# A change to a kernel

A Trainium2 kernel in Tile. Each change is traced through the code before it is run; then its result is given, and at the end why.

## The inputs

From the reference program:

~~~python
kernel_name = 'mk_sandwich_d1_jaxref_r4_7a4c79'
_drawn_inputs = setup_inputs
def setup_inputs(seed: int=0):
    np.random.seed(seed)
    _w = jnp.asarray
    def _L0_attn_setup():
        import jax, jax.numpy as jnp
        import numpy as np
        B, N, D = (8, 256, 256)
        H = 16
        HD = D // H
        key = jax.random.key(seed)
        ks = jax.random.split(key, 5)
        s = 0.02
        return {'x': jax.random.normal(ks[0], (B, N, D), dtype=jnp.float32), 'w_attn': jax.random.normal(ks[1], (D, 3 * D), dtype=jnp.float32) * s, 'b_attn': jnp.zeros((3 * D,), dtype=jnp.float32), 'w_proj': jax.random.normal(ks[2], (D, D), dtype=jnp.float32) * s, 'b_proj': jnp.zeros((D,), dtype=jnp.float32)}
    _L0_attn_in = _L0_attn_setup()
    def _L0_ffn_setup():
        import jax, jax.numpy as jnp
        import numpy as np
        D_IN, D_HID = (256, 1024)
        def _ternary(key, shape):
            return jax.random.randint(key, shape, -1, 2).astype(jnp.float32)
        def _tlin(x, w, s):
            return jnp.einsum('bsi,oi->bso', x, w) * s
        key = jax.random.key(seed)
        ks = jax.random.split(key, 12)
        inv = lambda fan: 1.0 / np.sqrt(fan).astype(np.float32)
        return {'x': jax.random.normal(ks[0], (4, 512, D_IN), dtype=jnp.float32), 'w1_w': _ternary(ks[1], (D_HID, D_IN)), 'w1_s': jax.random.uniform(ks[2], (D_HID,), dtype=jnp.float32) * inv(D_IN), 'w2_w': _ternary(ks[3], (D_HID, D_IN)), 'w2_s': jax.random.uniform(ks[4], (D_HID,), dtype=jnp.float32) * inv(D_IN), 'h1_w': _ternary(ks[5], (D_HID, D_HID)), 'h1_s': jax.random.uniform(ks[6], (D_HID,), dtype=jnp.float32) * inv(D_HID), 'h2_w': _ternary(ks[7], (D_HID, D_HID)), 'h2_s': jax.random.uniform(ks[8], (D_HID,), dtype=jnp.float32) * inv(D_HID), 'w3_w': _ternary(ks[9], (D_IN, D_HID)), 'w3_s': jax.random.uniform(ks[10], (D_IN,), dtype=jnp.float32) * inv(D_HID)}
    _L0_ffn_in = _L0_ffn_setup()
    _d = {'L0_attn_x': _L0_attn_in['x'], 'L0_attn_w_attn': _L0_attn_in['w_attn'], 'L0_attn_b_attn': _L0_attn_in['b_attn'], 'L0_attn_w_proj': _L0_attn_in['w_proj'], 'L0_attn_b_proj': _L0_attn_in['b_proj'], 'L0_ffn_w1_w': _L0_ffn_in['w1_w'], 'L0_ffn_w1_s': _L0_ffn_in['w1_s'], 'L0_ffn_w2_w': _L0_ffn_in['w2_w'], 'L0_ffn_w2_s': _L0_ffn_in['w2_s'], 'L0_ffn_h1_w': _L0_ffn_in['h1_w'], 'L0_ffn_h1_s': _L0_ffn_in['h1_s'], 'L0_ffn_h2_w': _L0_ffn_in['h2_w'], 'L0_ffn_h2_s': _L0_ffn_in['h2_s'], 'L0_ffn_w3_w': _L0_ffn_in['w3_w'], 'L0_ffn_w3_s': _L0_ffn_in['w3_s']}
    _x0 = _d['L0_attn_x']
    _d['L0_attn_x'] = jax.random.normal(jax.random.fold_in(jax.random.key(seed), 1), (1, 4096, 256), dtype=_x0.dtype)
    del _x0
    return _d
def setup_inputs(seed=0):
    import zlib
    import numpy as np
    out = dict(_drawn_inputs(seed))
    spreads = {'L0_attn_b_attn': (0.0, 0.1), 'L0_attn_b_proj': (0.0, 0.1)}
    factors = {}
    for name, (base, spread) in spreads.items():
        noise = np.random.default_rng([zlib.crc32(name.encode()), seed]).standard_normal(out[name].shape)
        drawn = base * np.exp(spread * noise) if base else spread * noise
        out[name] = jnp.asarray(drawn.astype(out[name].dtype))
    for name, factor in factors.items():
        out[name] = (out[name] * factor).astype(out[name].dtype)
    return out
~~~

## The kernel

This version passes the check below. Parts that the changes do not touch are left out, as marked.

~~~python
from collections import deque
from contextlib import ExitStack
from itertools import chain, cycle
import concourse.bass as bass
import concourse.tile as tile
from concourse import mybir
from concourse._compat import with_exitstack
from concourse.masks import make_identity
F32 = mybir.dt.float32
F32R = mybir.dt.float32r
AF = mybir.ActivationFunctionType
ALU = mybir.AluOpType
AX = mybir.AxisListType
PSUM = bass.MemoryType.PSUM
P = 128
QB = 512
NT = QB // P
# ... lines 18 to 23 stand in the diff
class Background:
    BESIDE, PE, ACT, HEAD = "beside", "pe", "act", "head"
# ... lines 26 to 31 stand in the diff
            self.beside()
            done = next(gen, False)
        return done
    def add(self, name, gen, size, products=0):
        self.work.append([name, gen, size, True, products])
    def run(self, job):
        job[2] = max(job[2] - 1, 0)
        job[4] -= job[3] == self.PE
        job[3] = self.piece(job[1])
        if job[3] is False:
            self.work.remove(job)
        return job[3] is not False
    def step(self):
        while self.work:
            if self.run(self.work[0]):
                return
    def pace(self, left):
        for _ in range(-(-sum(size for _, _, size, *_ in self.work) // left)):
            self.step()
    def beat(self, slack, places):
        crowded = sum(job[4] for job in self.work) > places
        acts = min(slack + 1, 3) if slack else int(crowded)
        clear = True
        for job in list(self.work):
            if job[3] == self.ACT:
                while acts and job[3] == self.ACT:
                    acts -= 1
                    self.run(job)
            elif job[3] == self.PE:
# ... lines 61 to 66 stand in the diff
    def finish(self, name=None):
        while self.work and (name is None or any(w[0] == name for w in self.work)):
            self.step()
@with_exitstack
def sandwich_kernel(
    ctx: ExitStack,
# ... lines 73 to 89 left out
):
    nc = tc.nc
    S, D = x.shape
    F = w1.shape[1]
    H = 16
    HD = D // H
    HW = 32
    VW = HD + 1
    G = H // 4
    NB = S // QB
    DC = D // P
    FC = F // P
    SCALE = HD ** -0.5
    const = ctx.enter_context(tc.tile_pool(name="const", bufs=1))
    lent = []
    xpool = ctx.enter_context(tc.tile_pool(name="xpool", bufs=3))
    scratch = ctx.enter_context(
        tc.tile_pool(name="scratch", bufs=1, space=bass.MemoryType.DRAM)
    )
    stat = ctx.enter_context(tc.tile_pool(name="stat", bufs=3))
    def rows(src, j):
        return src[j * QB : (j + 1) * QB, :].rearrange("(t p) d -> p t d", p=P)
# ... lines 112 to 114 left out
        return t
    x1 = [
        scratch.tile([QB, D], F32, tag=f"x1_{j}", name=f"x1_{j}") for j in range(NB)
# ... lines 118 to 130 stand in the diff
        for key, src in sources.items()
    }
    ident = const.tile([P, P], F32, tag="ident", name="ident")
    make_identity(nc, ident)
    nc.vector.tensor_reduce(
        other, ident.rearrange("p (h e) -> p e h", e=HW)[:, HD, :], AX.X, ALU.add
    )
    nc.vector.tensor_scalar(other, other, -1.0, 1.0, ALU.mult, ALU.add)
    neghalf = const.tile([P, NT], F32, tag="neghalf", name="neghalf")
# ... lines 140 to 177 left out
    pieces = ctx.enter_context(tc.tile_pool(name="pieces", bufs=1))
    def piece(tag, name, dtype=F32):
        return pieces.tile([P, QB], dtype, tag=tag, name=name)
# ... lines 181 to 186 left out
    for key, at in (("h1", 0), ("h2", FC)):
# ... lines 188 to 197 left out
    PREP, PROJECT, NORM = 26, 28, 12
    def project(j, room):
        last = j == NB - 1
# ... lines 201 to 203 left out
        heads = weighed[j].rearrange("g (h e) n -> (g h) e n", e=HW)
        nc.sync.dma_start(out=sums, in_=heads[:, HD, :].rearrange("h (a n) -> h a n", a=8))
        for _ in range(5 if 1 < j < NB - 1 else 3):
# ... lines 207 to 219 left out
        for _ in range(4):
# ... lines 221 to 228 left out
        for half in range(0, NT, 2):
# ... lines 230 to 259 left out
        if not last:
            for t in range(NT):
# ... lines 262 to 264 left out
                yield Background.ACT if t < NT - 1 else True
        rstd = (layernorm_rstd if last else rstd_of)(mv)
        for t in range(NT):
            (normalize if last else shift_and_scale)(
                y[:, t, :], y[:, t, :], mv, rstd, t, nc.gpsimd
            )
            nc.gpsimd.tensor_tensor(y[:, t, :], y[:, t, :], xj[:, t, :], ALU.add)
# ... lines 272 to 291 stand in the diff
            for _ in range(3):
                yield True
        else:
            xb[j] = early
        xj = xb[j]
        mv = stat.tile([P, NT, 2], F32, tag="mv", name=f"mvf_{j}")
        for t in range(NT):
            layernorm_stats(xj[:, t, :], mv, t)
            yield True
        rstd = layernorm_rstd(mv)
        xh = room.tokens(j)
        for t in range(NT):
            normalize(xh[:, t, :], xj[:, t, :], mv, rstd, t)
# ... lines 305 to 311 stand in the diff
                    pts[c][:, t * P : (t + 1) * P], xh[:, t, c * P : (c + 1) * P], ident
                )
        done(pts)
        yield True
    ALL_ENGINES = {
        mybir.EngineType.PE,
# ... lines 318 to 330 left out
    def attention(shared):
        xT0, W = [], {}
        if not shared:
            xb.clear()
            xb.update({j: load_block(j) for j in range(2)})
        with ExitStack() as actx:
            aw = actx.enter_context(tc.tile_pool(name="aw", bufs=1))
            kv = actx.enter_context(tc.tile_pool(name="kv", bufs=1))
            wk2 = actx.enter_context(tc.tile_pool(name="wk2", bufs=2))
# ... lines 340 to 357 stand in the diff
                    return [wk1.tile([P, DC, QB], F32, tag=t, name=f"{t}o_{j}") for t in ("o", "T")]
                def tokens(self, j):
                    return wk1.tile([P, NT, D], F32, tag="y", name=f"y_{j}")
            wqk = [piece(f"wqk{d}", f"wqk{d}") for d in range(DC)]
            for d in range(DC):
# ... lines 363 to 395 left out
                )
                return ones, identr, mask
            ones, identr, mask = (None,) * 3 if shared else constants()
# ... lines 399 to 405 stand in the diff
                for j in range(NB)
# ... lines 407 to 413 stand in the diff
                        ps,
                        lhsT=wqk[d][:, i * D + c * P : i * D + (c + 1) * P],
                        rhs=xTs[j][:, d, :],
                        start=(d == 0),
                        stop=(d == DC - 1),
# ... lines 419 to 447 left out
            def queries(j, g):
                qT[j, g] = [
                    load_rows(f"q{pr}", f"q{pr}_{j}_{g}", "q", j, 4 * g + 2 * pr) for pr in range(2)
                ]
            chunks = [(n, c) for n in range(G * NB) for c in range(n // G + 1)]
            RING = 2 * NB
            kT, asked = {}, [0]
            def keys(n, c):
                for pr in range(2):
                    kT[n, c, pr] = load_rows(
                        f"k{asked[0] % RING}_{pr}", f"k{n}_{c}_{pr}", "k", c, 4 * (n % G) + 2 * pr
# ... lines 459 to 465 stand in the diff
                        return
                    keys(*chunks[asked[0]])
                    if n >= 2 * G:
                        return
            xTs = {}
            def prep(j, engine=nc.gpsimd):
# ... lines 472 to 476 left out
                ahead = j < 2
# ... lines 478 to 506 left out
                lent.append(True)
                nc.scalar.copy(xT, ps)
                yield Background.PE
                for s in "kq":
                    for c in range(DC):
# ... lines 512 to 518 stand in the diff
                            nc.tensor.matmul(
                                ps[:, t, :],
                                lhsT=xT[:, c, (half + t) * P : (half + t + 1) * P],
                                rhs=wv[:, c, :],
                                start=(c == 0),
                                stop=(c == DC - 1),
                            )
                    lent.append(True)
                    nc.scalar.copy(
                        v_heads[:, half : half + 2, :, 0:HD],
                        ps.rearrange("p t (h d) -> p t h d", d=HD),
# ... lines 530 to 542 stand in the diff
                    mx = stat.tile([P, 4, NB], F32, tag="mx", name=f"mx_{j}_{g}_{t}")
                    for c in range(j + 1):
# ... lines 545 to 551 stand in the diff
                    self.diagonal = c == j
                def products(self):
                    j, g, t, c, pr = self.at
                    n = self.n
                    for i, ps in enumerate(self.ps.values()):
                        r = slice(i * P // 2, (i + 1) * P // 2)
                        nc.tensor.matmul(
                            ps[:, 0:n],
                            lhsT=qT[j, g][pr][r, t * P : (t + 1) * P],
                            rhs=kT[G * j + g, c, pr][r, 0:n],
                            start=True,
                            stop=True,
                        )
                def finish(self, hold=False):
                    j, g, t, c, pr = self.at
                    n = self.n
                    heads = list(self.ps.items())
                    if hold:
                        h, ps = heads.pop(0)
                        held = const.tile(
                            [P, QB], F32, tag=f"xT0{'hl'[c % 2]}", name=f"held_{j}_{g}_{t}_{c}"
# ... lines 573 to 580 stand in the diff
                                held[:, 0:n],
                                held[:, 0:n],
                                -3.0e38,
# ... lines 584 to 586 left out
                                accum_out=self.mx[:, h, c : c + 1],
# ... lines 588 to 606 left out
                    neg, mcol = self.neg, self.mcol
# ... lines 608 to 612 left out
                    high = stat.tile([P, NT, 4], F32R, tag="high", name=f"high_{j}_{g}")
                    nc.vector.tensor_copy(high, neg)
                    col = mcol.rearrange("p t (i pr e) -> p t pr i e", i=2, pr=2)
                    by_pair = [a.rearrange("p t (pr i) -> p t pr i", pr=2) for a in (neg, high)]
# ... lines 617 to 653 stand in the diff
                        nc.tensor.matmul(
                            ps[:, t * P : (t + 1) * P],
                            lhsT=self.mcol[:, t, :],
# ... lines 657 to 664 left out
            class ScoreUnit:
                def __init__(self, j, g, kt, pr, alone=False):
                    self.at = j, g, kt, pr
                    c, tt = divmod(kt, NT)
                    self.k = kT[G * j + g, c, pr][:, tt * P : (tt + 1) * P]
                    self.diagonal = c == j
                    self.q0 = tt * P if self.diagonal else 0
                    name = f"s_{j}_{g}_{kt}_{pr}"
                    if alone:
                        self.ps = [bank(f"{name}_{i}") for i in range(2)]
                    else:
                        both = ps_s.tile([P, 2, QB], F32, tag="s", name=name)
                        self.ps = [both[:, i, :] for i in range(2)]
                    self.sources = [p[:, None, :] for p in self.ps] if alone else [both]
                def products(self):
                    j, g, kt, pr = self.at
                    for m in range(1 if shared else 2):
                        for i in range(2):
                            r = slice(i * P // 2, (i + 1) * P // 2)
                            nc.tensor.matmul(
                                self.ps[i][:, self.q0 :],
                                lhsT=ones[pr][r, :] if m else self.k[r, :],
                                rhs=(mT[j, g] if m else qT[j, g][pr])[r, self.q0 :],
# ... lines 688 to 693 stand in the diff
                    e = ep.tile([P, 2, QB], F32, tag="e", name=f"e_{j}_{g}_{kt}_{pr}")
                    at = 0
                    for ps in self.sources:
                        n = ps.shape[1]
                        nc.scalar.activation(
# ... lines 699 to 705 stand in the diff
                        at = e[:, :, q0 : q0 + P]
                        nc.gpsimd.affine_select(
                            out=at,
                            in_=at,
                            compare_op=ALU.is_ge,
                            fill=0.0,
                            base=0,
                            pattern=[[0, 2], [1, P]],
                            channel_multiplier=-1,
                        )
                    return e
# ... lines 717 to 723 stand in the diff
                    if not self.queue or self.queue[0][0] > now:
# ... lines 725 to 730 stand in the diff
                        o = (4 * g + h) * VW
                        nc.tensor.matmul(
# ... lines 733 to 760 stand in the diff
            def halve_weights():
                places = [
                    (key, (slice(c * P, (c + 1) * P), slice(o, o + PW)))
                    for key, src in sources.items()
                    for c in range(src.shape[0] // P)
                    for o in range(0, src.shape[1], PW)
# ... lines 767 to 777 left out
                for n, (key, at) in enumerate(places):
# ... lines 779 to 783 left out
                    hi = wk2.tile([P, PW], F32R, tag="wh", name="wh")
                    nc.gpsimd.tensor_copy(hi, w)
                    nc.gpsimd.tensor_tensor(w, w, hi, ALU.subtract)
                    nc.gpsimd.tensor_scalar(w, w, 0.0, None, ALU.is_equal)
                    nc.gpsimd.tensor_tensor(fit, fit, w, ALU.mult)
# ... lines 789 to 803 stand in the diff
            def first_features(pts):
                xT0.extend(
                    const.tile([P, DC, QB], F32R, tag=f"xT0{p}", name=f"xT0{p}") for p in "hl"
                )
                for c in range(DC):
                    hi, lo = (t[:, c, :] for t in xT0)
                    nc.scalar.copy(hi, pts[c])
                    nc.vector.tensor_tensor(lo, pts[c], hi, ALU.subtract)
            items = [(j, g) for j in range(NB) for g in range(G)]
            count = [NT * (j + 1) for j, g in items]
            first = [sum(count[:n]) for n in range(len(items) + 1)]
            stream = (pair for item in items for pair in maxima(*item))
            rows_due = deque()
            def issue(unit, **how):
# ... lines 818 to 824 stand in the diff
                    rows_due.popleft()[1].to_rows()
            ahead, begun_pair, item = [], [], (0, 0)
            def unit_beside():
                j, g = item
                if not begun_pair and 1 <= j < NB - 1 and g < G - 1 and len(ahead) < NT:
                    begun_pair.extend(next(stream))
                    ahead.append(1)
                if begun_pair:
                    issue(MaxUnit(*begun_pair.pop(0)))
            values = Values()
            alone = cycle((False, False, True))
            issued = now = 0
# ... lines 837 to 845 left out
            nc.vector.tensor_tensor(bp, bp, ps, ALU.add)
            for j in range(2):
                work = prep(j, (nc.vector, nc.gpsimd)[j])
                while bg.piece(work) is not False:
                    pass
                if j == 0:
# ... lines 852 to 929 stand in the diff
            f1 = fctx.enter_context(tc.tile_pool(name="f1", bufs=1))
            f2 = fctx.enter_context(tc.tile_pool(name="f2", bufs=2))
            hp = fctx.enter_context(tc.tile_pool(name="hp", bufs=2 if halves else 3))
            ps_f = fctx.enter_context(tc.tile_pool(name="ps_f", bufs=6, space=PSUM))
            ps_t = fctx.enter_context(tc.tile_pool(name="ps_t", bufs=2, space=PSUM))
            fctx.enter_context(tc.manual_schedule(engines=ALL_ENGINES))
            def single(ap):
                return ap.bitcast(F32R) if halves else ap
# ... lines 938 to 943 stand in the diff
                    return [
                        t for i in range(parts, 3) for t in activations(DC, f"oi{i}_{parts}")
                    ]
# ... lines 947 to 952 left out
            room, bg = Room(), Background()
# ... lines 954 to 1031 left out
                    in_=y[:, ts, :],
                )
            for j in range(NB):
                xT = xTs[j]
# ... lines 1036 to 1043 stand in the diff
                    za, = linear("w1", [oc], xT, DC, f"za{parts}_{j}")
                    zb, = linear("w2", [oc], xT, DC, f"zb{parts}_{j}")
                    sl = f2.tile([P, QB], F32, tag="sl", name=f"sl{parts}_{j}_{oc}")
                    nc.scalar.activation(sl, za, AF.Silu, scale=s1[:, oc : oc + 1])
# ... lines 1048 to 1053 left out
                if j + 1 < NB:
                    norm = norm_block(j + 1, room, keep_features(j + 1), early)
# ... lines 1056 to 1091 left out
                for t, ps in chain(outputs(range(2), 2), *(outputs([t]) for t in range(2, NT))):
                    nc.vector.tensor_tensor(y[:, t, :], ps[:, 0:D], s3, ALU.mult)
                    layernorm_stats(y[:, t, :], mv, t)
                    if j == NB - 1:
                        one = slice(t, t + 1)
                        due.append((j, y, mv, one, layernorm_rstd(mv[:, one, :])))
                        while len(due) > (t < NT - 1):
                            leave(*due.pop(0))
# ... lines 1100 to 1111 stand in the diff
    import numpy as np
    import concourse.bacc as bacc
    from concourse.bass_utils import run_bass_kernel_spmd
# ... lines 1115 to 1129 left out
    args = [
        nc.dram_tensor(k, v.shape, mybir.dt.from_np(v.dtype), kind="ExternalInput").ap()
# ... lines 1132 to 1138 left out
~~~

## The check

Each version is built for the chip and then run in the instruction-level simulator with its race detector on. The run must end, and the outputs must be finite and agree with the reference within bounds. A version can fail by a data race, a semaphore race, a deadlock, NaN or inf, wrong values, a read of memory that it has not written, or a refusal by the build. The simulator fills memory that was never written with NaN and refuses most reads of bytes that still belong to an earlier tile. Tile gives a tile its slot at its first write; tiles of one tag take their slots in the order in which the code first writes them, while other ready work may be reordered; a deadlock over slots is found when the kernel is built.

## Change 1, to the kernel above

~~~diff
--- before.py
+++ after.py
@@ -18,6 +18,7 @@
 NEG = -1.0e30
 EPS = 1e-5
 LEAST = 2.0**-12
+RISE = 24.0
 LAG = 2
 EARLY = 2
 LEAD = 3
@@ -26,6 +27,7 @@
     def __init__(self, beside=lambda: None):
         self.work = deque()
         self.beside = beside
+        self.at = 0
     def piece(self, gen):
         done = next(gen, False)
         while done == self.BESIDE:
@@ -61,6 +63,21 @@
                 if clear and (slack or crowded):
                     self.run(job)
                     slack = crowded = 0
+            elif clear or job[3] != self.HEAD:
+                self.run(job)
+            clear = clear and not job[4]
+    def even(self, every):
+        self.at = (self.at + 1) % every
+        pe, act, clear = not self.at, True, True
+        for job in list(self.work):
+            if job[3] == self.ACT:
+                if act:
+                    act = False
+                    self.run(job)
+            elif job[3] == self.PE:
+                if clear and pe:
+                    pe = False
+                    self.run(job)
             elif clear or job[3] != self.HEAD:
                 self.run(job)
             clear = clear and not job[4]
@@ -118,13 +135,11 @@
     ]
     xb = {j: load_block(j) for j in range(2)}
     flag = ctx.enter_context(tc.tile_pool(name="flag", bufs=1)).tile(
-        [1, 1], mybir.dt.int32, tag="flag", name="flag"
+        [1, 2], mybir.dt.int32, tag="flag", name="flag"
     )
-    least, other, close = (ctx.enter_context(tc.tile_pool(name=n, bufs=1)).tile([P, m], F32, tag=n, name=n) for n, m in (("least", G * NB), ("other", 1), ("close", 1)))
-    distant = ctx.enter_context(tc.tile_pool(name="distant", bufs=1)).tile(
-        [1, 1], mybir.dt.int32, tag="distant", name="distant"
-    )
-    lows = scratch.tile([1, P], F32, tag="lows", name="lows")
+    checks = ctx.enter_context(tc.tile_pool(name="checks", bufs=1))
+    least = checks.tile([P, G * NB], F32, tag="least", name="least")
+    other = checks.tile([P, 1], F32, tag="other", name="other")
     sources = {"w1": w1, "w2": w2, "h1": h1, "h2": h2, "w3": w3}
     rounded = {
         key: scratch.tile(list(src.shape), F32, tag=f"r_{key}", name=f"r_{key}")
@@ -272,20 +287,6 @@
             yield True
         nc.sync.dma_start(out=rows(x1[j], 0), in_=y)
         yield True
-    def tell_distant():
-        nc.vector.tensor_reduce(close, least, AX.X, ALU.min)
-        nc.vector.tensor_scalar(close, close, LEAST, None, ALU.is_ge)
-        nc.vector.tensor_tensor(close, close, other, ALU.max)
-        yield True
-        nc.sync.dma_start(out=lows.rearrange("o p -> p o"), in_=close)
-        row = const.tile([1, P], F32, tag="row", name="row")
-        nc.sync.dma_start(out=row, in_=lows)
-        for _ in range(4):
-            yield True
-        total = stat.tile([1, 1], F32, tag="total", name="total")
-        nc.vector.tensor_reduce(total, row, AX.X, ALU.add)
-        nc.vector.tensor_scalar(distant, total, float(P), None, ALU.is_lt)
-        yield True
     def norm_block(j, room, done, early=None):
         if early is None:
             xb[j] = load_block(0, x1[j])
@@ -305,7 +306,7 @@
         yield True
         if early is not None:
             yield True
-        pts = [room.bank(f"ptf_{j}_{c}") for c in range(DC)]
+        pts = room.banks(f"ptf_{j}")
         for c in range(DC):
             for t in range(NT):
                 nc.tensor.transpose(
@@ -340,18 +341,27 @@
             wk1 = actx.enter_context(tc.tile_pool(name="wk1", bufs=1))
             qp = actx.enter_context(tc.tile_pool(name="qp", bufs=3))
             if shared:
-                top = actx.enter_context(tc.tile_pool(name="top", bufs=3))
+                top = actx.enter_context(tc.tile_pool(name="top", bufs=2))
             ep = actx.enter_context(tc.tile_pool(name="ep", bufs=5))
-            ps_s = actx.enter_context(tc.tile_pool(name="ps_s", bufs=2, space=PSUM))
+            ps_s = actx.enter_context(
+                tc.tile_pool(name="ps_s", bufs=3 if shared else 2, space=PSUM)
+            )
             ps_av = actx.enter_context(tc.tile_pool(name="ps_av", bufs=1, space=PSUM))
-            ps_m = actx.enter_context(tc.tile_pool(name="ps_m", bufs=3, space=PSUM))
+            ps_m = actx.enter_context(
+                tc.tile_pool(name="ps_m", bufs=1 if shared else 3, space=PSUM)
+            )
             def bank(name):
                 return ps_m.tile([P, 512], F32, tag="m", name=name)
             def two_banks(name):
                 return ps_s.tile([P, 2, QB], F32, tag="s", name=name)
             class Room:
                 def bank(self, name):
-                    return two_banks(name)[:, 0, :]
+                    return bank(name) if shared else two_banks(name)[:, 0, :]
+                def banks(self, name):
+                    if shared:
+                        both = two_banks(name)
+                        return [both[:, c, :] for c in range(DC)]
+                    return [self.bank(f"{name}_{c}") for c in range(DC)]
                 def block(self, j):
                     return xpool.tile([P, NT, D], F32, tag="x", name=f"x{j}")
                 def features(self, j):
@@ -399,7 +409,6 @@
             nc.scalar.dma_start(out=wp, in_=w_proj.rearrange("(c p) f -> p c f", p=P))
             nc.scalar.dma_start(out=bp, in_=b_proj.partition_broadcast(P))
             vb, qT, mT, shifts = [], {}, {}, {}
-            lead, WAIT = (4, 6) if shared else (LEAD, 4)
             halves_of = {
                 (s, j): scratch.tile([H, 2, 2, HD, QB], F32, tag=f"{s}_{j}", name=f"{s}_{j}")
                 for s in "kq"
@@ -407,7 +416,7 @@
             }
             def features(j, s, c, engine):
                 i = "qk".index(s)
-                ps = two_banks(f"p{s}_{j}_{c}")[:, 0, :]
+                ps = room.bank(f"p{s}_{j}_{c}")
                 for d in range(DC):
                     yield Background.BESIDE
                     nc.tensor.matmul(
@@ -459,7 +468,7 @@
                     )
                 asked[0] += 1
             def ask(n, kt):
-                while asked[0] < len(chunks) and chunks[asked[0]][0] <= n + 2:
+                while asked[0] < len(chunks) and chunks[asked[0]][0] <= n + (1 if shared else 2):
                     if asked[0] >= RING and chunks[asked[0] - RING] >= (n, (kt - 1) // NT):
                         return
                     if n >= 2 * G and kt % 2:
@@ -512,7 +521,7 @@
                         yield from features(j, s, c, engine)
                         yield Background.PE
                 for half in range(0, NT, 2):
-                    ps = two_banks(f"pv_{j}_{half}")[:, 0, :].rearrange("p (t f) -> p t f", t=2)
+                    ps = room.bank(f"pv_{j}_{half}").rearrange("p (t f) -> p t f", t=2)
                     for t in range(2):
                         yield Background.BESIDE
                         for c in range(DC):
@@ -530,13 +539,6 @@
                     )
                     yield Background.PE if half < NT - 2 else True
             def maxima(j, g):
-                if shared:
-                    mx = top.tile([P, 4 * NT * NB], F32, tag="mx_all", name=f"mx_{j}_{g}")
-                    for t in range(NT):
-                        for c in range(j + 1):
-                            n = QB if c < j else (t + 1) * P
-                            yield [(j, g, t, c, pr, n, mx) for pr in (1, 0)]
-                    return
                 mcol = mcols[g % 2]
                 neg = stat.tile([P, NT, 4], F32, tag="neg", name=f"neg_{j}_{g}")
                 for t in range(NT):
@@ -545,7 +547,7 @@
                         n = QB if c < j else (t + 1) * P
                         yield [(j, g, t, c, pr, n, mx, neg, mcol) for pr in (1, 0)]
             class MaxUnit:
-                def __init__(self, j, g, t, c, pr, n, mx, neg=None, mcol=None):
+                def __init__(self, j, g, t, c, pr, n, mx, neg, mcol):
                     self.at = j, g, t, c, pr
                     self.n, self.mx, self.neg, self.mcol = n, mx, neg, mcol
                     self.ps = {h: bank(f"pm_{j}_{g}_{t}_{c}_{h}") for h in (2 * pr, 2 * pr + 1)}
@@ -573,8 +575,6 @@
                         )
                         nc.scalar.copy(held[:, 0:n], ps[:, 0:n])
                         heads.append((h, held))
-                    if shared:
-                        return self.overall(heads, held if hold else None)
                     for h, ps in heads:
                         if not self.diagonal and hold and ps is held:
                             nc.vector.tensor_scalar(
@@ -617,37 +617,7 @@
                     nc.vector.tensor_copy(col[:, :, :, :, 0], by_pair[1])
                     nc.vector.tensor_tensor(col[:, :, :, :, 1], *by_pair, ALU.subtract)
                     return True
-                def overall(self, heads, held):
-                    j, g, t, c, pr = self.at
-                    mx, n = self.mx, self.n
-                    for h, ps in heads:
-                        at = 4 * (t * (j + 1) + c) + h
-                        if ps is held:
-                            nc.vector.tensor_scalar(
-                                ps[:, 0:n],
-                                ps[:, 0:n],
-                                -3.0e38,
-                                None,
-                                ALU.max,
-                                ALU.max,
-                                accum_out=mx[:, at : at + 1],
-                            )
-                        else:
-                            nc.vector.tensor_reduce(mx[:, at : at + 1], ps[:, 0:n], AX.X, ALU.max)
-                    if not (pr == 0 and self.diagonal and t == NT - 1):
-                        return False
-                    col = stat.tile([P, 1], F32, tag="col", name=f"col_{j}_{g}")
-                    nc.vector.tensor_reduce(col, mx[:, 0 : 4 * NT * (j + 1)], AX.X, ALU.max)
-                    nc.sync.dma_start(out=highest[j * G + g, :, None], in_=col)
-                    self.all = top.tile([P, P], F32, tag="all", name=f"all_{j}_{g}")
-                    nc.sync.dma_start(out=self.all, in_=highest[j * G + g].partition_broadcast(P))
-                    return True
                 def to_rows(self):
-                    if shared:
-                        j, g = self.at[:2]
-                        shift = shifts[j, g] = stat.tile([P, 1], F32, tag="shift", name=f"shift_{j}_{g}")
-                        nc.vector.tensor_reduce(shift, self.all, AX.X, ALU.max, negate=True)
-                        return
                     j, g = self.at[:2]
                     ps = two_banks(f"pmt_{j}_{g}")[:, 0, :]
                     for t in range(NT):
@@ -688,6 +658,14 @@
                                 start=(m == 0),
                                 stop=(shared or m == 1),
                             )
+                def maximum(self):
+                    both, out = self.sources[0], next(columns)
+                    if self.q0:
+                        nc.vector.tensor_reduce(out, both[:, :, self.q0 :], AX.XY, ALU.max)
+                    else:
+                        nc.vector.tensor_reduce(
+                            out, both.rearrange("p a n -> p (a n)"), AX.X, ALU.max
+                        )
                 def finish(self):
                     j, g, kt, pr = self.at
                     q0 = self.q0
@@ -699,7 +677,7 @@
                             e[:, at : at + n, q0:],
                             ps[:, :, q0:],
                             AF.Exp,
-                            **({"bias": shifts[j, g]} if shared else {}),
+                            **({"bias": shifts[j]} if shared else {}),
                         )
                         at += n
                     if self.diagonal:
@@ -717,7 +695,7 @@
             class Values:
                 def __init__(self):
                     self.queue = deque()
-                    self.av = None
+                    self.av = self.part = self.again = None
                 def add(self, j, g, kt, q0, es, now):
                     self.queue.append((now + LAG, j, g, kt, q0, es))
                 def step(self, now):
@@ -725,6 +703,7 @@
                         return
                     _, j, g, kt, q0, es = self.queue.popleft()
                     last = NT * (j + 1) - 1
+                    settled = shared and (j, g) == items[-1] and kt == NT * j - 1
                     if self.av is None:
                         self.av = ps_av.tile([P, QB], F32, tag="av", name=f"av_{j}_{g}")
                     for h in range(4):
@@ -733,28 +712,44 @@
                             self.av[h * HW : (h + 1) * HW, q0:],
                             lhsT=vb[kt // NT][:, kt % NT, o : o + HW],
                             rhs=es[h // 2][:, h % 2, q0:],
-                            start=(kt == 0),
-                            stop=(kt == last),
+                            start=(kt == 0 or kt == self.again),
+                            stop=(kt == last or settled),
                         )
+                    if settled:
+                        self.part = wk1.tile([P, QB], F32, tag="av_sb", name=f"part_{j}_{g}")
+                        nc.vector.tensor_copy(self.part, self.av)
+                        self.av, self.again = bank(f"av_{j}_{g}_rest"), kt + 1
+                        nc.vector.tensor_reduce(least[:, -1:], self.part, AX.X, ALU.min)
+                        nc.vector.tensor_reduce(close, least, AX.X, ALU.min)
+                        nc.vector.tensor_scalar(close, close, LEAST, None, ALU.is_ge)
+                        nc.vector.tensor_tensor(close, close, other, ALU.max)
                     if kt == last:
-                        av_sb = wk1.tile([P, QB], F32, tag="av_sb", name=f"av_sb_{j}_{g}")
-                        lent.append(True)
-                        nc.scalar.copy(av_sb, self.av)
+                        if self.part is None:
+                            av_sb = wk1.tile([P, QB], F32, tag="av_sb", name=f"av_sb_{j}_{g}")
+                            lent.append(True)
+                            nc.scalar.copy(av_sb, self.av)
+                        else:
+                            av_sb = self.part
+                            nc.vector.tensor_tensor(av_sb, av_sb, self.av, ALU.add)
                         self.av = None
                         nc.sync.dma_start(out=weighed[j][g], in_=av_sb)
-                        if shared:
+                        if shared and (j, g) != items[-1]:
                             at = j * G + g
                             nc.vector.tensor_reduce(
                                 least[:, at : at + 1], av_sb, AX.X, ALU.min
                             )
                         if g == G - 1 and j < NB - 1:
                             bg.add(("project", j), project(j, room), PROJECT, 2)
-            if shared:
-                highest = scratch.tile([G * NB, P], F32, tag="highest", name="highest")
-            else:
+            if not shared:
                 mcols = [aw.tile([P, NT, P], F32R, tag=f"mcol{i}", name=f"mcol{i}") for i in range(2)]
                 for mcol in mcols:
                     nc.gpsimd.memset(mcol.bitcast(F32), 0.0)
+            if shared:
+                run, within, close = (
+                    aw.tile([P, n], F32, tag=tag, name=tag)
+                    for n, tag in ((2, "run"), (NB, "within"), (1, "close"))
+                )
+                nc.gpsimd.memset(run, -3.0e38)
             PW = 256
             fit = aw.tile([P, PW], F32, tag="fit", name="fit")
             nc.gpsimd.memset(fit, 1.0)
@@ -789,15 +784,32 @@
                     done.append((key, at, hi))
                     yield True
                 store()
-            def count_low():
-                col = stat.tile([P, 1], F32, tag="col", name="col")
-                nc.vector.tensor_reduce(col, fit, AX.X, ALU.add)
-                ps = two_banks("pcol")[:, 0, :]
-                nc.tensor.transpose(ps[0:1, 0:P], col, ident)
-                total = stat.tile([1, 1], F32, tag="total", name="total")
-                nc.vector.tensor_reduce(total, ps[0:1, 0:P], AX.X, ALU.add)
-                nc.vector.tensor_scalar(flag, total, float(P * PW), None, ALU.is_lt)
-            bg = Background(lambda: unit_beside())
+            def rise_of(at, cols, name):
+                rise = stat.tile([P, cols.shape[1]], F32, tag="rise", name=name)
+                nc.vector.tensor_scalar(
+                    rise, cols, shifts[at], RISE, ALU.add, ALU.is_le
+                )
+                nc.vector.tensor_reduce(within[:, at : at + 1], rise, AX.X, ALU.min)
+            def next_shift(j):
+                nc.vector.tensor_reduce(run[:, 1:2], mxs[j][:, 0 : 6 * NT * (j + 1)], AX.X, ALU.max)
+                nc.vector.tensor_reduce(run[:, 0:1], run, AX.X, ALU.max)
+                spread(run[:, 0:1], j + 1)
+            def spread(col, j):
+                ps = bank(f"pshift_{j}")[:, 0:P]
+                nc.tensor.matmul(
+                    ps, lhsT=col.to_broadcast([P, P]), rhs=ident, start=True, stop=True
+                )
+                shifts[j] = aw.tile([P, 1], F32, tag=f"shift{j}", name=f"shift{j}")
+                nc.vector.tensor_reduce(shifts[j], ps, AX.X, ALU.max, negate=True)
+            def count_unfit():
+                good = stat.tile([P, 2], F32, tag="good", name="good")
+                nc.vector.tensor_reduce(good[:, 0:1], fit, AX.X, ALU.min)
+                nc.vector.tensor_reduce(good[:, 1:2], within, AX.X, ALU.min)
+                nc.vector.tensor_tensor(good[:, 1:2], good[:, 1:2], close, ALU.mult)
+                ps = two_banks("pgood")[0:1, 0, 0:2]
+                nc.tensor.matmul(ps, lhsT=neghalf[:, 0:1], rhs=good, start=True, stop=True)
+                nc.vector.tensor_scalar(flag, ps, -0.5 * P, None, ALU.is_gt)
+            bg = Background((lambda: None) if shared else (lambda: unit_beside()))
             halving = halve_weights()
             actx.enter_context(tc.manual_schedule(engines=ALL_ENGINES))
             room = Room()
@@ -818,7 +830,7 @@
                 unit.products()
                 done = unit.finish(**how)
                 if done is True:
-                    rows_due.append((now + WAIT, unit))
+                    rows_due.append((now + 4, unit))
                 return done
             def rows_of(limit):
                 while rows_due and rows_due[0][0] <= limit:
@@ -852,78 +864,113 @@
                     for n in range(2):
                         queries(*items[n])
                         keys(*chunks[n])
-            while issued < first[1] + lead:
-                for args in next(stream):
-                    issue(MaxUnit(*args))
-                issued += 1
-            rows_of(now + WAIT)
-            for n, (j, g) in enumerate(items):
-                if n + 2 < len(items):
-                    queries(*items[n + 2])
-                if g == G - 1 and j < EARLY:
-                    bg.finish(("prep", j + 2))
-                if g == 1 and j > EARLY:
+            mxs = {}
+            for n, (j, g) in enumerate(items) if shared else ():
+                if n + 1 < len(items) and items[n + 1] not in qT:
+                    queries(*items[n + 1])
+                if g == 0:
+                    mxs[j] = top.tile([P, 2 * G * NT * (j + 1)], F32, tag="mx", name=f"mx_{j}")
+                    columns = iter(mxs[j][:, i : i + 1] for i in range(2 * G * NT * (j + 1)))
+                if g == 2 and j + 1 < NB:
                     bg.finish(("prep", j + 1))
-                if shared and (j, g) == (NB - 2, 1):
+                if (j, g) == (NB - 2, 1):
                     for key in ("w1", "w2"):
                         W[key] = weight_pieces(key, TAGS[key])
                         load_pieces(rounded[key], W[key])
                 if (j, g) == (NB - 1, G - 2):
-                    for _ in halving if shared else ():
+                    for _ in halving:
                         pass
                     bg.add(("norm", 0), norm_block(0, room, first_features), NORM)
-                if shared and (j, g) == (NB - 1, G - 1):
+                if (j, g) == (NB - 1, G - 1):
                     W["h1"] = weight_pieces("h1", TAGS["h1"])
                     load_pieces(rounded["h1"], W["h1"])
-                item = j, g
-                if g == G - 1:
-                    issued += len(ahead)
-                    ahead.clear()
-                begun = issued
-                goal = min(first[min(n + 2, len(items))] + lead, first[-1])
                 for kt in range(count[n]):
                     ask(n, kt)
-                    if (g, kt) == (0, 2) and j + 2 < NB:
-                        bg.add(("prep", j + 2), prep(j + 2), PREP, 7)
-                    due = begun + (goal - begun) * (kt + 1) // count[n] - issued
-                    if shared and goal == first[-1]:
-                        due = min(begun + kt + 1, goal) - issued
-                    pairs = [next(stream) for _ in range(due)]
-                    issued += due
-                    es = []
-                    if pairs:
-                        unit = MaxUnit(*pairs[0][0])
-                        issue(unit, hold=not (lent or xT0) and unit.n > QB // 2 and kt <= NT * j)
-                        lent.clear()
-                    es = [
-                        issue(ScoreUnit(j, g, kt, pr, not pairs and next(alone)))
-                        for pr in range(2)
-                    ]
-                    if pairs:
-                        issue(MaxUnit(*pairs[0][1]))
+                    if (g, kt) == (0, 2) and 0 < j < NB - 1:
+                        bg.add(("prep", j + 1), prep(j + 1), PREP, 7)
+                    if (g, kt) == (0, 3) and j:
+                        rise_of(j - 1, mxs[j - 1], f"rise_{j}")
+                    units = [ScoreUnit(j, g, kt, pr) for pr in range(2)]
+                    for unit in units:
+                        unit.products()
+                        unit.maximum()
+                        if n or kt:
+                            es = [*es[-1:], unit.finish()]
+                    if not n and not kt:
+                        nc.vector.tensor_reduce(run[:, 0:1], mxs[0][:, 0:2], AX.X, ALU.max)
+                        spread(run[:, 0:1], 0)
+                        es = [unit.finish() for unit in units]
                     values.step(now + 1)
-                    for pair in pairs[1:]:
-                        for args in pair:
-                            issue(MaxUnit(*args))
                     now += 2
                     values.add(j, g, kt, max(kt - NT * j, 0) * P, es, now - 1)
-                    rows_of(now)
-                    if j < EARLY:
-                        bg.pace(count[n] - kt + count[n] * max(G - 2 - g, 0))
-                    else:
-                        past = max(kt - NT * j, 0)
-                        bg.beat(past, (NT - 1) * (G + 1 - g) - past)
-                    if shared and j > 0 and kt % 4 == 2 and kt < NT * j:
+                    bg.even(j + 1)
+                    if j > 0 and kt % 4 == 2 and kt < NT * j:
                         next(halving, None)
-                rows_of(now + 2)
-                if shared and n == len(items) - 2:
-                    count_low()
+                if g == G - 2 and j + 1 < NB:
+                    next_shift(j)
+            if shared:
+                rise_of(NB - 1, mxs[NB - 1], "rise_last")
+                values.step(now)
+                now += 1
+                count_unfit()
+            if not shared:
+                while issued < first[1] + LEAD:
+                    for args in next(stream):
+                        issue(MaxUnit(*args))
+                    issued += 1
+                rows_of(now + 4)
+                for n, (j, g) in enumerate(items):
+                    if n + 2 < len(items):
+                        queries(*items[n + 2])
+                    if g == G - 1 and j < EARLY:
+                        bg.finish(("prep", j + 2))
+                    if g == 1 and j > EARLY:
+                        bg.finish(("prep", j + 1))
+                    if (j, g) == (NB - 1, G - 2):
+                        bg.add(("norm", 0), norm_block(0, room, first_features), NORM)
+                    item = j, g
+                    if g == G - 1:
+                        issued += len(ahead)
+                        ahead.clear()
+                    begun = issued
+                    goal = min(first[min(n + 2, len(items))] + LEAD, first[-1])
+                    for kt in range(count[n]):
+                        ask(n, kt)
+                        if (g, kt) == (0, 2) and j + 2 < NB:
+                            bg.add(("prep", j + 2), prep(j + 2), PREP, 7)
+                        due = begun + (goal - begun) * (kt + 1) // count[n] - issued
+                        pairs = [next(stream) for _ in range(due)]
+                        issued += due
+                        if pairs:
+                            unit = MaxUnit(*pairs[0][0])
+                            hold = not (lent or xT0) and unit.n > QB // 2 and kt <= NT * j
+                            issue(unit, hold=hold)
+                            lent.clear()
+                        es = [
+                            issue(ScoreUnit(j, g, kt, pr, not pairs and next(alone)))
+                            for pr in range(2)
+                        ]
+                        if pairs:
+                            issue(MaxUnit(*pairs[0][1]))
+                        values.step(now + 1)
+                        for pair in pairs[1:]:
+                            for args in pair:
+                                issue(MaxUnit(*args))
+                        now += 2
+                        values.add(j, g, kt, max(kt - NT * j, 0) * P, es, now - 1)
+                        rows_of(now)
+                        if j < EARLY:
+                            bg.pace(count[n] - kt + count[n] * max(G - 2 - g, 0))
+                        else:
+                            past = max(kt - NT * j, 0)
+                            bg.beat(past, (NT - 1) * (G + 1 - g) - past)
+                    rows_of(now + 2)
             while values.queue:
                 values.step(now)
                 now += 1
             bg.finish()
         return xT0, W
-    def feed_forward(halves, xT0, W, tell=False):
+    def feed_forward(halves, xT0, W):
         parts = 2 if halves else 1
         with ExitStack() as fctx:
             fw = fctx.enter_context(tc.tile_pool(name="fw", bufs=1))
@@ -938,6 +985,8 @@
             class Room:
                 def bank(self, name):
                     return ps_t.tile([P, QB], F32, tag="t", name=f"{name}_{parts}")
+                def banks(self, name):
+                    return [self.bank(f"{name}_{c}") for c in range(DC)]
                 def block(self, j):
                     return f1.tile([P, NT, D], F32, tag="yf", name=f"x{j}_{parts}")
                 def features(self, j):
@@ -1036,8 +1085,6 @@
                 ha = activations(FC, f"ha{parts}_{j}")
                 if j + 1 < NB:
                     early = load_block(0, x1[j + 1])
-                if j == 0 and tell:
-                    bg.add("distant", tell_distant(), 8)
                 if j == 1:
                     bg.add("project", project(NB - 1, room), PROJECT)
                 for oc in range(FC):
@@ -1100,12 +1147,11 @@
                 if j < NB - 1:
                     leave(j, y, mv, slice(0, NT), layernorm_rstd(mv))
     ahead = attention(True)
-    low = nc.values_load(flag, min_val=0, max_val=1)
+    low, far = (nc.values_load(flag[:, i : i + 1], min_val=0, max_val=1) for i in range(2))
     with tc.If(low < 1) as either:
-        feed_forward(True, *ahead, True)
+        feed_forward(True, *ahead)
     with either.Else():
-        feed_forward(False, *ahead, True)
-    far = nc.values_load(distant, min_val=0, max_val=1)
+        feed_forward(False, *ahead)
     with tc.If(far > 0):
         feed_forward(False, *attention(False))
 def kernel(**inputs):
~~~

### Trace

1. The hunks in order.
   - `RISE`, a new constant; `self.at` and `even`: a new pacing routine for the background jobs.
   - `flag` grows to `[1, 2]`. `least` and `other` share one pool, `distant` and `lows` go, and `tell_distant` is removed.
   - `norm_block` takes `room.banks`.
   - In the shared pass: `top` 3 to 2 slots, `ps_s` 2 to 3, `ps_m` 3 to 1, and `Room.bank` returns tag `m`.
   - `features` and the value products use `room.bank`. `ask` looks one item ahead.
   - The shared branches of `maxima` and `MaxUnit` go, and `ScoreUnit.maximum` arrives. The bias becomes `shifts[j]`.
   - `Values` splits the last item into `part` and a rest bank.
   - New tiles `run` and `within`, with `close` moved beside them; new functions `rise_of`, `next_shift`, `spread`, `count_unfit`.
   - The shared loop is rewritten; the unshared loop keeps its old body. Both flags are loaded before the first `If`.

2. PSUM space. Shared: `ps_s` 3 x 2 banks, `ps_av` 1, `ps_m` 1, which is 8. Unshared: 4 + 1 + 3 = 8. The Trainium skill gives 8 banks per partition, so both fit exactly.

3. Can the single `m` slot hang? In the value products of `prep`, the matmuls are followed by `nc.scalar.copy` and only then by the yield, so fill and drain sit in one piece. `norm_block` needs two banks filled before `done(pts)`, and it now gets both halves of one `two_banks` tile. `even` lets a later job's PE piece run only while `clear` holds, which an earlier job with products left turns off. The bodies of `project` and the tail of `features` are left out, so their drains cannot be checked here.

4. The rest bank. NB = 8, and the last item is (7, 3) with kt 0 to 31. `settled` is true at kt = 27: `stop=True`, the copy to `part`, then `self.again` = 28. At kt = 28 `q0` = 0, so the `start` matmul covers all 512 columns in each of four 32-partition quadrants, and kt = 29, 30, 31 add from columns 128, 256, 384. Does clearing by one head hurt another? Each head has its own quadrant, and the Trainium skill puts the zero region at bank x written quadrants. No. The final sum reads `part` from SBUF and one PSUM operand, which is legal on VectorE. The norm job takes `ps_s`, not `m`.

5. `e` tiles. At iteration k, `now` = 2k. An entry from iteration i is due at 2i + 3, and `step(2k + 1)` pops i = k - 1. Live tiles are two from k - 1 and two from k, under 5 slots. The line `es = [*es[-1:], unit.finish()]` gives [old, new0] and then [new0, new1], and the first iteration sets `es` in its own branch.

6. Is a shift read before it is written? For j = 0, `run[:, 0:1]` is reduced from `mxs[0][:, 0:2]`, both columns written by the two `maximum` calls, then `spread` runs before the two `finish` calls. For j + 1, `next_shift(j)` after g = 2 reads 6·4·(j + 1) columns, exactly those of three items. `run` is set to -3.0e38 first, so column 1 is defined. The matmul of the broadcast column with `ident` gives out[i, q] = col[q], and the negated maximum reaches every partition.

7. `mxs` has 2·4·4·(j + 1) columns: 32 at j = 0, 256 at j = 7. With two slots, `mx_2` needs the slot of `mx_0`, whose last read is `rise_of(0)` at (1, 0), kt = 3. That read is issued long before `mx_2`'s first write. `maximum` reads PSUM with VectorE while `finish` reads it with ScalarE, and the tracker orders two engines on one bank.

8. The flags. `within` columns 0 to 6 are written at the next block's kt = 3 and column 7 by `rise_last`. `least` columns 0 to 30 are written when each item ends, column 30 at the start of (7, 3), and column 31 at `settled`, before `close` reduces all 32. The late `values.step(now)` pops nothing, since the last entry is due one later; `close` does not need it. With all ones the matmul gives -0.5·128 = -64 if `neghalf` holds -0.5, as its name says, and `is_gt -64` yields 0; any zero raises it to -63.5 or more. The sign is right. The printed inputs have projection weights scaled by 0.02, so a rise of 24 is far off, and the third pass would cover it anyway.

9. Keys and queries. At (j, 3) the next item is (j + 1, 0), and `bg.finish(("prep", j + 1))` runs at g = 2. For j = 7, 32 kt at one request every two gives 16, against 8 chunks needed. At j = 2, 12 kt give 6, against at most 4. The ring test compares a chunk at least two items before the requested one with the current one, so it does not block.

10. One order does change. Before, `prep` 7 was finished at (6, 1) just ahead of loading `w1` and `w2`. Now it is added at (6, 0), kt = 2, and `even(7)` allows a PE piece every seventh beat. Seven products take about 49 beats against 28 in the item, so it is unfinished at (6, 1). If `TAGS["w1"]` reuses `wqk0`, the load waits on matmuls issued later. Would that close a cycle? The keys of (6, 1) were asked in (6, 0), and the finish at (6, 2) precedes the next scores, but stores by `prep` could sit behind the blocked load. The tags and queues are left out, so no cycle can be shown.

11. Space. `rise` adds 3 x 1 KiB in `stat`, `top` drops from about 3 to 2 KiB, and the const `row` goes. Growth is about 2 KiB; the total cannot be formed.

12. Weighing. The printed accesses close: the riskiest new one is the rest bank, closed by `start=(kt == 0 or kt == self.again)` at q0 = 0. What remains is the weight load ahead of `prep` 7 (a possible deadlock over slots) and the space total, both resting on lines left out. The forecast is a pass, with deadlock the likeliest failure.

Verdict before the run: it passes the check (chance of passing: 65 in 100).

### Result

The version deadlocked.

~~~text
DeadlockException: Deadlock detected!
Tile w1_0_0_8513 (needed by I-8517, InstDMACopy from kernel.py::206) is waiting for a slot of tag 'wqk0' of pool 'pieces' (bufs=1); all of that tag's slots are held by wqk0_160.
Tile s_6_1_15_1_8888 (needed by I-8894, InstMatmult from kernel.py::654) is waiting for a slot of tag 's' of pool 'ps_s' (bufs=3); all of that tag's slots are held by s_6_1_14_0_8863, s_6_1_14_1_8864, s_6_1_15_0_8887.
If the tiles on a line above must be live at the same time, raise bufs= for their tag or give some of them another tag.
  line 1181, in kernel: with tile.TileContext(nc) as tc:
~~~

## Trying a fix

Step 10 found it: `w1_0_0_8513`, loaded at (6, 1), wants tag `wqk0` while `wqk0_160` still awaits matmuls of unfinished `prep` 7. The `s_6_1_14` and `s_6_1_15` tiles show PSUM stuck in that item. The load must follow `bg.finish(("prep", 7))`, hence (6, 2).

~~~diff
--- before.py
+++ after.py
@@ -874,5 +874,5 @@
                 if g == 2 and j + 1 < NB:
                     bg.finish(("prep", j + 1))
-                if (j, g) == (NB - 2, 1):
+                if (j, g) == (NB - 2, 2):
                     for key in ("w1", "w2"):
                         W[key] = weight_pieces(key, TAGS[key])
~~~

At (6, 2) the finish call stands just above the load, so every `prep` 7 use of `wqk0` is issued first. The rounded `w1` and `w2` had all their halving steps before (6, 1) already, and `h1` still loads at (7, 3). No tile is added. The risks left are the single `m` bank under the hidden drains of `project`, or a race that the deadlock hid. Chance of passing: 77 in 100.

The patched version passed the check.

The run confirms that moving the load below the finish ends the deadlock and shows no second fault; the patched version was not run on a chip. The patch cures the fault and keeps the new pacing. It issues the `w1` and `w2` loads one item later. Finishing `prep` 7 at (6, 1), above the old load, is another place to mend, which no run tested.

## Why change 1 failed

A new tile in a single-slot tag waits for the last reader of the old one, so those readers must be issued without depending on the load. The rule comes from the build's slot wait together with code order. Before the change, `if g == 1 and j > EARLY:` finished `prep` just above the load; with the finish at `g == 2`, the scores of a whole item came between them. The messages name both waits, but the dependence that holds those scores behind the blocked load lies in lines left out, so that link of the cycle is inferred.

On a chip. The build stops while the instructions are being ordered, so no program exists and nothing reaches a chip.

The trace in hindsight. Step 10 reached the place and then let it go: it ended "no cycle can be shown", and step 12 forecast a pass.

Its reassurance, that "the finish at (6, 2) precedes the next scores", overlooked the scores of (6, 1) itself, which lie between the load and that finish. The diff printed the decisive contrast: the old loop had `bg.finish(("prep", j + 1))` at g = 1, above the `(NB - 2, 1)` load, while the new one has `if g == 2 and j + 1 < NB:` with the load left at g = 1. `wqk` is allocated by `piece` from a bufs=1 pool, so that old order looked like a protection that the change removed.

One comparison can be tightened: the item has 28 beats, as step 10 says, but only 26 of them remain in (6, 0) once the job is added at kt = 2, room for at most four PE pieces. The conclusion stands. The patched version restores the old order, with the load below the finish.

To carry over. When a change delays the point where background work is forced to finish, check each load that stood just after it: if the load needs a slot that the unfinished work still reads, its wait depends on instructions issued later, and the build deadlocks where those instructions in turn wait on the load or on something queued behind it.
